# A change to a kernel

A Trainium2 kernel in raw Bass. Each change is traced through the code before it is run; then its result is given, and at the end why.

## The inputs

From the reference program:

~~~python
kernel_name = 'mk_decoder_preln_d1_seqx_r8_d90bc3'
~~~

The reference program's inputs, by name, type and shape:

~~~text
x: float32 [64, 64, 128]
ctx_1024: float32 [64, 64, 128]
L0_attn_W_DQ: float32 [128, 32]
L0_attn_b_DQ: float32 [32]
L0_attn_W_UQ: float32 [32, 1024]
L0_attn_b_UQ: float32 [1024]
L0_attn_W_DKV: float32 [128, 32]
L0_attn_b_DKV: float32 [32]
L0_attn_W_UK: float32 [32, 1024]
L0_attn_b_UK: float32 [1024]
L0_attn_W_UV: float32 [32, 1024]
L0_attn_b_UV: float32 [1024]
L0_attn_W_QR: float32 [32, 256]
L0_attn_b_QR: float32 [256]
L0_attn_W_KR: float32 [128, 32]
L0_attn_b_KR: float32 [32]
L0_attn_W_O: float32 [1024, 128]
L0_attn_b_O: float32 [128]
L0_xattn_Wg: float32 [128, 8]
L0_xattn_bg: float32 [8]
L0_xattn_W1: float32 [8, 128, 512]
L0_xattn_b1: float32 [8, 512]
L0_xattn_W2: float32 [8, 512, 128]
L0_xattn_b2: float32 [8, 128]
L0_ffn_gate_w: float32 [32, 128]
L0_ffn_gate_bias: float32 [32]
L0_ffn_w_gate: float32 [32, 64, 128]
L0_ffn_w_up: float32 [32, 64, 128]
L0_ffn_w_down: float32 [32, 128, 64]
L0_ffn_sh_gate: float32 [128, 128]
L0_ffn_sh_up: float32 [128, 128]
L0_ffn_sh_down: float32 [128, 128]
~~~

## The kernel

This version passes the check below. Parts that the changes do not touch are left out, as marked.

~~~python
import math
from contextlib import ExitStack
import concourse.bass as bass
from concourse import mybir
F32 = mybir.dt.float32
F32R = mybir.dt.float32r
U32 = mybir.dt.uint32
I32 = mybir.dt.int32
ALU = mybir.AluOpType
ACT = mybir.ActivationFunctionType
AX = mybir.AxisListType
ds = bass.ds
P = 128
T, D = 4096, 128
NT = T // P
ST = 512
NS = T // ST
TPS = ST // P
# ... lines 19 to 30 left out
E2, I2 = 32, 64
NP2 = E2 // 2
NC2 = NP2 + 1
GR, GE, TOPG = 8, 4, 4
NG = NC2 // 4 * 3 + 1
# ... lines 36 to 40 left out
FIRST_AT = dict(gather=10, cmb=11, rstd=15, pxn=(14, 3), pxT_ps=15, pxT=16, lg=17, lgS=18, back=18, sc=19, rt_a=(19, 1),
                rt_b=(20, 1), rt_c=(21, 1), rt_d=(22, 1), c_ps=22, cT=23)
# ... lines 43 to 46 left out
HEAD = dict(xn=((-12, 0), (-11, 1), (-9, 2), (-9, 3)), xT=((-7, 0),), xh=((-6, 0),), xl=((-6, 0),), kv=((-5, 0),),
# ... lines 48 to 56 left out
CTX = dict(turn=(-6, -4, -3, -2), copy=(-4, -3, -2, -1), product=(-3, -2, -1, 0), read=(-2, -1, 0, 1), back=(1, 2))
PARTS = ((0, 4), (4, 8), (8, 16), (16, 32))
def head_steps(n, names):
    return [(name, (n - offset) // TPS, part) for name in names for offset, part in HEAD[name]
            if (n - offset) % TPS == 0 and 0 <= (n - offset) // TPS < NS]
SM_SCALE = 1.0 / math.sqrt(DK + DR)
HUGE = 1e30
# ... lines 64 to 70 stand in the diff
NBG = NP2 // BG
SLOTS = dict(cmbA=-3, cmbB=-3, paggr=-2, prstd=-2, pnb=0, pxn=1, pxT_ps=3, pxT=3, fxl=4, lg=6, lgS=6, back=7, sc=8, rt_a=9,
             rt_b=10, rt_c=11, rt_d=12, c_ps=19, cT=19, accS=13, tp=14, x2=14)
FIRST = dict(cmbA=4, cmbB=4, paggr=4, pnb=5, pxn=6, pxT_ps=8, pxT=8, fxl=9, lg=10, lgS=10, back=11, sc=11, rt_a=12, rt_b=13,
             rt_c=14, rt_d=15, c_ps=19, cT=19)
def steps_at(i, p):
    steps = [(name, 1) for name, s in FIRST.items() if divmod(s, NC2) == (i, p)]
    return steps + [(name, j) for name, s in SLOTS.items() if name not in ("accS", "tp", "x2")
                    for j in [i + 1 - s // NC2] if s % NC2 == p and 2 <= j < NS]
def weighted_at():
    steps, done = {}, 0
    for n in range(NS * NC2):
        left = NS * NC2 - 1 - n
        last = max(1, done, n + 1 - min(BEHIND, left))
        steps[n], done = range(done, last), last
    assert done == NS * NC2
    return steps
def down_at():
    steps = {n: [] for n in range(NS * NC2 + LAG2)}
    for n, some in weighted_at().items():
        for m in some:
            steps[n + FAST + sum(m >= at for at in GROWN)].append(m)
# ... lines 93 to 104 stand in the diff
    def round(self, j):
        self.base, self.k = j * self.per, 0
    def done(self, ins):
        self.k += 1
        ins.then_inc(self.sem, 1)
# ... lines 110 to 112 left out
def decoder_kernel(nc, x, ctx_in, W_DQ, b_DQ, W_UQ, b_UQ, W_DKV, b_DKV, W_UK, b_UK, W_UV, b_UV, W_QR, b_QR,
# ... lines 114 to 124 left out
    cs = nc.dram_tensor("c_rows", (NS, E2, ST), F32, kind="Internal").ap()
    xs_v, ys_v = (z.rearrange("(b p t) d -> b p t d", p=P, t=TPS) for z in (xs, ys))
    with ExitStack() as stack:
# ... lines 128 to 130 left out
        bank = [stack.enter_context(nc.psum_tensor(f"bank{i}", [P, 512], F32)) for i in range(4)]
# ... lines 132 to 137 left out
        gwT = sb("gwT", [P, E2])
        gbias = sb("gbias", [P, E2])
        ident = sb("ident", [P, P])
        before = sb("before", [P, GR, GR])
        mhalf = sb("mhalf", [P, NT])
        meps = sb("meps", [P, TPS])
        spare = sb("spare", [P, 1])
# ... lines 145 to 151 left out
        with ExitStack() as outer:
# ... lines 153 to 200 left out
            ctxb = a("ctxb", [P, NS, TPS, P])
# ... lines 202 to 213 left out
            gwf = a("gwf", [E2, D])
            bo_row = a("bo_row", [1, D])
            brow, gbrow = a("brow", [1, E1]), a("gbrow", [1, E2])
# ... lines 217 to 222 left out
        bcb = a("bcb", [P, NP2, ST])
        yg = a("yg", [P, 2, TPS, 2, D])
        fxh, fxl = (a(n, [P, 2 * ST], F32R) for n in ("fxh", "fxl"))
        cT = a("cT", [P, P])
        lgS = a("lgS", [P, P])
        cw = a("cw", [P, TPS, E2])
        accS = a("accS", [P, ST])
        st6p = a("st6p", [P, TPS, 6])
        mvp = a("mvp", [P, TPS, 2])
        xnp = a("xnp", [P, TPS, D])
        xTt = a("xTt", [P, ST])
        scores = a("scores", [P, TPS, E2])
        sb_s, msk, rep = (a(n, [P, TPS, E2]) for n in ("sb_s", "msk", "rep"))
        pairs = a("pairs", [P, TPS * GR, 6])
        gsc = a("gsc", [P, TPS, GR])
        gtop = a("gtop", [P, TPS, 8])
        grep = a("grep", [P, TPS, GR])
        nb = a("nb", [P, TPS, 1])
        top8 = a("top8", [P, TPS, 8])
        csum = a("csum", [P, TPS, 1])
        with ExitStack() as st:
            h1h, h1l = (allocator(st)(n, [P, NB1, ST], F32R) for n in ("h1h", "h1l"))
        r_s = a("r_s", [P, RB2, ST])
# ... lines 246 to 253 stand in the diff
            xg = b("xg", [P, XB, TPS, D])
            with ExitStack() as turned:
                raw = allocator(turned)("raw", [P, RAWS, F1])
            yT = b("yT", [P, 2, ST])
            ysb = b("ysb", [P, 2, TPS, D])
# ... lines 259 to 261 left out
        t_s = a("t_s", [P, TB2, ST])
# ... lines 263 to 277 left out
        s_yg = [[sem(f"gathered{i}_{h}") for h in range(2)] for i in range(2)]
# ... lines 279 to 290 left out
        s_gsplit, s_gb, s_orow, s_cnt = sem("attn_weights_split"), sem("keys_low"), sem("orow"), sem("counts_read")
        s_f2ps, s_f2h, s_f2l = sem("f2_transposed"), sem("f2_high"), sem("f2_low")
        A = {n: sem("at_" + n) for n in (
            "xn xo xT xh xl kv_ps kvs kvh kv cq_ps cq k_ps kst v_ps vh s_ps max sm exp sum rden p pv pT_ps ph "
            "u_ps uh o_ps x1 bst mva eps rstd xs").split()}
# ... lines 296 to 302 stand in the diff
        s_out = sem("out_done")
        N_SMALL, N_BIAS = 16 * 7, 16 * 6
# ... lines 305 to 322 stand in the diff
            dve.memset(spare[:, :], 0.0)
        block = stack.enter_context(nc.Block())
        @block.sync
        def _(sp):
            def load_x(part):
                t = (slice(0, 8), slice(8, 16), slice(16, NT))[part]
# ... lines 329 to 345 left out
            for i in range(4, NS):
# ... lines 347 to 353 left out
            def load_raw(g):
                if g >= RAWS:
                    sp.wait_ge(s_f2ps, g - RAWS + 1)
                if g == NG - 1:
                    for n, sh in enumerate((sh_gate, sh_up, sh_down)):
                        sp.dma_start(f2_raw(g)[:, n, :], sh).then_inc(s_late, 16)
                    return
                w, e = (w_gate, w_up, w_down)[g // 4], slice(g % 4 * 8, g % 4 * 8 + 8)
# ... lines 362 to 410 left out
            def store_out(i):
                sp.wait_ge(F["x2"], i + 1)
                sp.dma_start(out_v[:, i * TPS:(i + 1) * TPS, :], x_all[:, i * TPS:(i + 1) * TPS, :]).then_inc(s_out, 16)
            def keep_c(j):
                sp.wait_ge(F["cT"], j + 1)
                for t in range(TPS):
                    sp.dma_start(cs[j][:, t * P:(t + 1) * P], cT[t * E2:(t + 1) * E2, :]).then_inc(s_cs, 16)
            def spread_c(j):
                sp.wait_ge(s_cs, 16 * TPS * (j + 1))
                rows = cs[j].rearrange("(k q) t -> q k t", q=2)
                for g in range(NBG):
                    at = slice(g * BG, (g + 1) * BG)
                    if j >= 1:
                        sp.wait_ge(F["t"], (j - 1) * NC2 + g * BG + 12)
# ... lines 425 to 443 left out
            sp.wait_ge(s_out, 16 * NS)
        @block.gpsimd
        def _(pool):
# ... lines 447 to 482 left out
            pool.affine_select(out=before[:, :, :], in_=before[:, :, :], compare_op=ALU.is_gt, fill=0.0,
                               base=0, pattern=[[1, GR], [-1, GR]], channel_multiplier=0).then_inc(s_consts, 1)
# ... lines 485 to 544 left out
            def w_high(b, part):
                if part == 0:
                    pool.wait_ge(s_w[b % WB], 48 * (b // WB + 1))
                if part == 0:
                    pool.wait_ge(B["up"], FB * (b - 1))
                if part == 1:
                    pool.wait_ge(B["dn"], FB * (b - 1))
                pool.tensor_scalar((W1h, W2h)[part][:, b % 2, :], wraw[:, b % WB, part, :], 1.0, 0.0, ALU.mult,
                                   ALU.add).then_inc(B[("w1h", "w2h")[part]], 1)
            def w2_low(b):
                pool.wait_ge(B["w2h"], b + 1)
                pool.tensor_tensor(W2l[:, b % 2, :], wraw[:, b % WB, 1, :], W2h[:, b % 2, :].bitcast(F32),
                                   ALU.subtract).then_inc(B["w2l"], 1)
            def w1_low(b):
                pool.wait_ge(B["w1h"], b + 1)
                pool.tensor_tensor(W1l[:, b % 2, :], wraw[:, b % WB, 0, :], W1h[:, b % 2, :].bitcast(F32),
                                   ALU.subtract).then_inc(B["w1l"], 1)
# ... lines 562 to 564 left out
            def gather(j, t):
                if t == 0 and j <= 2:
                    stored(min(E1 * (j + 1), NBK))
                if j >= 2 and t == 0:
                    pool.wait_ge(F["cmb"], TPS + 2 * (j - 2))
                for c in range(2):
                    pool.indirect_dma_start(
                        out=yg[:, j % 2, t, c, :], out_offset=None, in_=ys,
                        in_offset=bass.IndirectOffsetOnAxis(ap=posi[:, j * TPS + t, c:c + 1], axis=0))\
                        .then_inc(s_yg0[t] if j == 0 else s_yg[j % 2][t // 2], 16)
            def rstd(j):
                pool.wait_ge(F["pstat"], j + 1)
                pool.tensor_tensor(mvp[:, :, 1], mvp[:, :, 1], meps[:, :], ALU.add).then_inc(F["prstd"], 1)
                pool.wait_ge(F["prstd"], 2 * j + 1)
                pool.tensor_tensor(mvp[:, :, 1], mvp[:, :, 1], mhalf[:, 0:TPS], ALU.pow).then_inc(F["prstd"], 1)
            def combine(j, h):
                pool.wait_ge(s_yg[j % 2][h], 64 * ((j + 1) // 2))
                t = slice(j * TPS + 2 * h, j * TPS + 2 * h + 2)
                for c in range(2):
                    for u in (2 * h, 2 * h + 1):
                        ch.done(pool.tensor_scalar(yg[:, j % 2, u, c, :], yg[:, j % 2, u, c, :],
                                                   wts[:, j * TPS + u, c:c + 1], 0.0, ALU.mult, ALU.add))
                    ins = pool.tensor_tensor(x_all[:, t, :], x_all[:, t, :], yg[:, j % 2, 2 * h:2 * h + 2, c, :], ALU.add)
                    if c == 0:
                        ch.done(ins)
                ins.then_inc(F["cmb"], 1)
            for b in range(2, NBK):
# ... lines 592 to 596 left out
                w2_low(b)
                if 0 <= b - FIRST_AT["gather"] < TPS:
                    gather(0, b - FIRST_AT["gather"])
            for t in range(TPS):
                gather(1, t)
# ... lines 602 to 616 stand in the diff
                return act.activation(dst, src, ACT.Copy)
            for dst, b in ((wq_a, b_UQ), (wk_a, b_UK), (wv_a, b_UV)):
                act.dma_start(dst[DC:QR, :, :], b.rearrange("(o h k) -> o h k", o=1, h=H)).then_inc(s_heads, 16)
            wkv_v = wkv_f[:, :].rearrange("p (r k) -> p r k", r=2)
            for dst, src in ((wdq_f[:, 0:DC], W_DQ), (wdq_f[:, S:S + DC], W_DQ),
# ... lines 622 to 625 left out
            copy(warm[:, :], ident[:, 0:1])
# ... lines 627 to 629 left out
            copy(hq[:, :, 0:QR], heads[0]).then_inc(s_hqk, 1)
            act.wait_ge(s_hps, 3)
            act.wait_ge(s_consts, 2)
            copy(hv[:, :, :], heads[2][:, :, 0:DC])
            copy(hvb[:, :, 0:1], heads[2][:, :, DC:QR]).then_inc(s_hv, 1)
            def absorbed():
                act.wait_ge(s_gps, 1)
                copy(GA[:, :, :, :].rearrange("p k j c -> p j k c"),
                     bank[3][:, :].rearrange("p (j k c) -> p j k c", j=2, k=HP)).then_inc(s_G, 1)
                copy(kb[:, :], bank[4][:, 0:HP]).then_inc(s_G, 1)
            def spread_rows():
                act.wait_ge(s_rows, 1)
                copy(bgb[:, :], bank[0][:, 48:48 + E1]).then_inc(s_rowsS, 1)
                copy(gbias[:, :], bank[0][:, 64:64 + E2])
                copy(bT[:, :, 0:FB], bank[0][:, 0:NC1].rearrange("p (e c) -> p e c", c=FB))
                copy(bT[:, :, FB:FB + 1], bank[0][:, 192:192 + E1].unsqueeze(2))
                copy(gwT[:, :], bank[0][:, 128:128 + E2]).then_inc(s_rowsS, 1)
            def logits_out(q):
                act.wait_ge(s_lg1, q + 1)
                copy(lgT[:, q, :], bank[0][:, 0:2 * P]).then_inc(s_lgT, 1)
            def out_absorbed():
                act.wait_ge(s_ops, 1)
                copy(Nov[:, :, :], bank[5][:, 0:2 * D].rearrange("p (k d) -> p k d", k=2))
                copy(obz[:, :], bank[5][:, 2 * D:3 * D]).then_inc(s_N, 1)
            def out_bias():
                act.wait_ge(s_ops, 2)
                copy(obb[:, :], bank[0][:, 3 * D:4 * D]).then_inc(s_N, 1)
            def normalise1(m, t):
                if m >= 2 and t == 0:
                    act.wait_ge(A["xT"], m - 1)
                at = m * TPS + t
                for part, (first, _) in enumerate(PARTS):
                    if at == first:
# ... lines 663 to 667 left out
            def head(name, m, part):
# ... lines 669 to 671 left out
                if name == "xh":
                    act.wait_ge(A["xT"], m + 1)
                    if m >= 1:
                        act.wait_ge(A["cq_ps"], m)
                    copy(xnh[:, :], bank[1][:, :]).then_inc(A["xh"], 1)
# ... lines 677 to 695 left out
                if name == "vh":
# ... lines 697 to 702 left out
                    for j in range(2):
                        at = slice(j * S, (j + 1) * S)
                        ins = copy(vf[at, q, :, j, :], vp[at, :, :])
# ... lines 706 to 710 left out
            def transposed_p(n):
# ... lines 712 to 714 left out
                copy(ph[:, :], bank[6][:, :]).then_inc(A["ph"], 1)
            def values(n):
                act.wait_ge(A["u_ps"], n + 1)
                if n >= 1:
                    act.wait_ge(A["o_ps"], n)
                copy(uS[:, :, :], bank[7][:, 0:2 * P].rearrange("p (k t) -> p k t", t=P)).then_inc(A["uh"], 1)
            def sorted_high(b):
                act.wait_ge(B["xT_ps"], b + 1)
                if b >= 2:
                    act.wait_ge(B["up"], FB * (b - 1))
                copy(xh[:, b % 2, :], bank[6][:, :]).then_inc(B["xh"], 1)
            def first_weights(b, part):
                act.wait_ge(s_w[b], 48)
# ... lines 728 to 735 stand in the diff
            for n in range(-LEAD, NT + TAIL):
                if n == -8:
                    absorbed()
                for step in head_steps(n, ("vh", "kst", "kvS", "cqS", "xh", "xn")):
                    head(*step)
# ... lines 741 to 744 left out
                if n in CTX["read"]:
                    logits_out(CTX["read"].index(n))
                if n == 4:
                    out_bias()
                if 0 <= n - LAG["u"] < NT:
                    values(n - LAG["u"])
# ... lines 751 to 759 left out
                for g in TURN.get(n - 1, ()):
# ... lines 761 to 763 left out
            def y_tokens(b):
# ... lines 765 to 767 left out
                copy(ysb[:, b % 2, :, :].rearrange("p t d -> p (t d)"), bank[7][:, :]).then_inc(B["ysb"], 1)
            def normalise(j):
                act.wait_ge(F["pnb"], j + 1)
                act.wait_ge(F["pxT_ps"], j)
# ... lines 772 to 774 left out
                ins.then_inc(F["pxn"], 1)
            def prep_x(j):
                act.wait_ge(F["pxT_ps"], j + 1)
                copy(fxh[:, (j % 2) * ST:(j % 2 + 1) * ST], bank[7][:, :]).then_inc(F["fxh"], 1)
                if j >= 1:
                    copy(xTt[:, :], bank[7][:, :]).then_inc(F["xT"], 1)
            def prep_lg(j):
                act.wait_ge(F["lg"], j + 1)
                copy(lgS[:, :], bank[7][:, 0:P]).then_inc(F["lgS"], 1)
            def prep_sc(j):
                act.wait_ge(F["back"], j + 1)
                act.activation(scores[:, :, :], bank[7][:, P:P + TPS * E2].rearrange("p (t e) -> p t e", t=TPS),
                               ACT.Sigmoid).then_inc(F["sc"], 1)
            def prep_c(j):
                act.wait_ge(F["c_ps"], j + 1)
                if j >= 1:
                    act.wait_ge(s_cs, 16 * TPS * j)
                copy(cT[:, :], bank[7][:, 0:P]).then_inc(F["cT"], 1)
            for n in range(NCB + LAG1):
# ... lines 794 to 798 left out
                if c == 0:
                    for name, prep in (("pxT", prep_x), ("lgS", prep_lg), ("sc", prep_sc), ("cT", prep_c)):
# ... lines 801 to 806 left out
                act.wait_ge(B["up"], n + 1)
                if n >= NB1:
                    act.wait_ge(B["dn"], n - NB1 + 1)
# ... lines 810 to 812 left out
            def acc_out(j):
                act.wait_ge(F["dn"], (j + 1) * NC2)
                if j >= 1:
                    act.wait_ge(F["tp"], j)
                copy(accS[:, :], bank[6][:, :]).then_inc(F["accS"], 1)
            def silu(n):
                act.wait_ge(F["gate"], n + 1)
                if n >= RB2:
# ... lines 821 to 832 stand in the diff
                silu(n)
            for i in range(NS):
                for p in range(NC2):
                    n = i * NC2 + p
                    if i >= 1 and p == SLOTS["accS"]:
                        acc_out(i - 1)
                    for name, j in steps_at(i, p):
                        if name == "pxn":
                            normalise(j)
                        if name == "pxT":
                            prep_x(j)
                        if name == "lgS":
                            prep_lg(j)
                        if name == "sc":
# ... lines 847 to 856 stand in the diff
            tt, ts = dve.tensor_tensor, dve.tensor_scalar
            ch = Chain(dve, s_dchain)
            dve.memset(GB[KV:P, :, :, :].bitcast(F32), 0.0)
            dve.memset(cum[:, 0:1], 0.0)
            dve.memset(order[:, 0:1], 0.0)
# ... lines 862 to 864 left out
            def statistics(first, last):
                for t in range(first, last):
                    ins = dve.bn_stats(st6[:, t, :], x_all[:, t, :])
                ch.done(ins)
                for t in range(first, last):
                    ins = dve.bn_aggr(mv1[:, t, :], st6[:, t, :])
                ch.done(ins)
            def variance_eps(part):
                t = slice(*PARTS[part])
                ts(mv1[:, t, 1], mv1[:, t, 1], EPS, None, ALU.add).then_inc(s_stat, 1)
            def negated_mean1(part):
                dve.wait_ge(s_pow, part + 1)
                t = slice(*PARTS[part])
# ... lines 878 to 893 left out
            def keys_low():
                dve.wait_ge(s_G, 1)
                tt(GB[0:KV, :, :, :].rearrange("p k j c -> p j k c"),
                   bank[3][0:KV, :].rearrange("p (j k c) -> p j k c", j=2, k=HP),
                   GA[0:KV, :, :, :].rearrange("p k j c -> p j k c").bitcast(F32), ALU.subtract).then_inc(s_gb, 1)
            def out_bias():
                dve.wait_ge(s_small, N_SMALL)
                dve.wait_ge(s_N, 1)
                tt(obz[0:1, :], obz[0:1, :], bo_row[:, :], ALU.add).then_inc(s_orow, 1)
# ... lines 903 to 917 left out
            def reach_top(dst, values, top):
                ch.done(dve.tensor_reduce(top[:, :, :], values, AX.X, ALU.max))
                ch.done(tt(dst[:, :, :], values, top[:, :, :].to_broadcast([P, NT, E1]), ALU.is_equal))
            def first_key(dst, k):
                ch.done(tt(dst[:, :, :], dst[:, :, :], rev_b, ALU.mult))
                ch.done(dve.tensor_reduce(k[:, :, :], dst[:, :, :], AX.X, ALU.max))
            def only_first(dst, k):
                ch.done(tt(dst[:, :, :], dst[:, :, :], k[:, :, :].to_broadcast([P, NT, E1]), ALU.is_equal))
# ... lines 926 to 942 left out
            def router1_picked():
                first_key(pick2, key)
                only_first(pick2, key)
                tt(lgt[:, :, :], pick[:, :, :], pick2[:, :, :], ALU.add).then_inc(s_picked, 1)
                tt(second[:, :, :], second[:, :, :], best[:, :, :], ALU.subtract).then_inc(s_picked, 1)
            def router1_counts():
# ... lines 949 to 951 left out
                tt(pa[:, :, :].rearrange("p e t -> p (e t)"), within, cum[:, 0:E1 * NT], ALU.add).then_inc(s_cnt, 1)
# ... lines 953 to 993 left out
            def router1_weights():
# ... lines 995 to 997 left out
                ch.done(tt(wts[:, :, 1:2], wts[:, :, 0:1], second[:, :, :], ALU.mult))
# ... lines 999 to 1017 left out
            def add_out_bias(m):
                dve.wait_ge(A["xn"], m + 1)
                xr = x_all[:, m * TPS:(m + 1) * TPS, :]
                tt(xr, xr, obb[:, :].unsqueeze(1).to_broadcast([P, TPS, D]), ALU.add).then_inc(A["xo"], 1)
            def head(name, m, part):
                q = m % 2
                if name == "xl":
                    dve.wait_ge(A["xh"], m + 1)
                    tt(xnl[:, :], bank[1][:, :], xnh[:, :].bitcast(F32), ALU.subtract).then_inc(A["xl"], 1)
                if name == "kvlo":
                    dve.wait_ge(A["kvs"], m + 1)
                    at = kvS[KV:2 * KV, q, :]
                    dve.scalar_tensor_tensor(at, bank[2][KV:2 * KV, :], bkv[KV:2 * KV, :], at.bitcast(F32),
                                             ALU.add, ALU.subtract).then_inc(A["kv"], 1)
            def residual1(n):
# ... lines 1033 to 1035 left out
                tt(xr, xr, bank[0][:, 0:D], ALU.add).then_inc(A["x1"], 1)
            def scaled(m):
# ... lines 1038 to 1040 left out
                ts(xsb[:, m % SC, :], x_all[:, m, :], mva[:, m % 8, 0:1], mva[:, m % 8, 1:2],
                   ALU.subtract, ALU.mult).then_inc(A["xs"], 1)
# ... lines 1043 to 1047 left out
            def maximum(n):
# ... lines 1049 to 1056 left out
                tt(sm[:, b, :].rearrange("p (j k t) -> p j k t", j=2, k=HP), banked, top.to_broadcast([P, 2, HP, S]),
                   ALU.subtract).then_inc(A["sm"], 1)
            def first_weights_low(b, part):
                high, low = ((W1h, W1l), (W2h, W2l))[part]
                dve.wait_ge(B[("w1h", "w2h")[part]], b + 1)
                tt(low[:, b, :], wraw[:, b, part, :], high[:, b, :].bitcast(F32), ALU.subtract)\
# ... lines 1063 to 1077 stand in the diff
            for n in range(-LEAD, NT + TAIL):
                if n == -8:
                    keys_low()
                    negated_mean1(2)
                o, u, m = n - LAG["out"], n - LAG["sum"], n - LAG["xs"]
                if n == 6:
# ... lines 1084 to 1088 left out
                if 0 <= o < NT:
                    dve.wait_ge(A["x1"], o + 1)
                    dve.bn_stats(st6a[:, o % 2, :], x_all[:, o, :]).then_inc(A["bst"], 1)
                if 0 <= u < NT:
                    dve.wait_ge(A["sum"], u + 1)
                    dve.reciprocal(rden[:, u % NP, :, :], ssum[:, u % NP, :, :]).then_inc(A["rden"], 1)
                    if u >= NV:
                        dve.wait_ge(A["rden"], u + 1)
                        at = sm[:, u % NP, :].rearrange("p (h t) -> p h t", h=H)
                        tt(at, at, rden[:, u % NP, :, :].to_broadcast([P, H, S]), ALU.mult).then_inc(A["pv"], 1)
                if 0 <= o < NT:
                    dve.wait_ge(A["bst"], o + 1)
# ... lines 1101 to 1112 left out
                if n in CTX["copy"]:
                    context(CTX["copy"].index(n))
                statistics_rest(n)
                router1(n)
                if n % TPS == 0 and PB <= (n - 4) // TPS < NS:
# ... lines 1118 to 1120 left out
                for g in TURN.get(n - 2, ()):
# ... lines 1122 to 1127 left out
            def y_out(b):
                dve.wait_ge(B["dn"], FB * (b + 1))
# ... lines 1130 to 1133 left out
            def row_statistics(j, h):
                dve.wait_ge(F["cmb"], TPS + 2 * (j - 1) + h + 1)
                for t in (2 * h, 2 * h + 1):
                    ins = dve.bn_stats(st6p[:, t, :], x_all[:, j * TPS + t, :])
                ins.then_inc(F["bst"], 1)
            def aggregate(j):
                dve.wait_ge(F["bst"], TPS + 2 * j)
                dve.wait_ge(F["pxn"], j)
                for t in range(TPS):
                    ins = dve.bn_aggr(mvp[:, t, :], st6p[:, t, :])
                ins.then_inc(F["pstat"], 1)
            def negated_mean(j):
                dve.wait_ge(F["prstd"], 2 * (j + 1))
                if j >= 1:
                    dve.wait_ge(F["pxn"], j)
                dve.scalar_tensor_tensor(nb[:, :, :], mvp[:, :, 0:1], -1.0, mvp[:, :, 1:2], ALU.mult, ALU.mult)\
                    .then_inc(F["pnb"], 1)
            def low_x(j):
                dve.wait_ge(F["fxh"], j + 1)
                dve.wait_ge(F["xT"], j + 1)
                at = slice((j % 2) * ST, (j % 2 + 1) * ST)
                tt(fxl[:, at], bank[7][:, :], fxh[:, at].bitcast(F32), ALU.subtract).then_inc(F["fxl"], 1)
            def residual(j):
                dve.wait_ge(F["tp"], j + 1)
                xr = x_all[:, j * TPS:(j + 1) * TPS, :]
                tt(xr, xr, bank[7][:, :].rearrange("p (t d) -> p t d", t=TPS), ALU.add).then_inc(F["x2"], 1)
            def route_groups(j):
                dve.wait_ge(F["sc"], j + 1)
# ... lines 1162 to 1190 left out
            def route_weights(j):
# ... lines 1192 to 1196 left out
                if j >= 1:
                    dve.wait_ge(F["c_ps"], j)
                dve.scalar_tensor_tensor(cw[:, :, :], rep[:, :, :], SCALE2,
                                         csum[:, :, :].to_broadcast([P, TPS, E2]), ALU.mult, ALU.mult)\
                    .then_inc(F["cw"], 1)
            prep = dict(cmbA=lambda j: row_statistics(j, 0), cmbB=lambda j: row_statistics(j, 1), paggr=aggregate, pnb=negated_mean,
                        fxl=low_x, rt_a=route_groups, rt_b=route_rank, rt_c=route_experts, rt_d=route_weights)
            def gated(n):
                dve.wait_ge(F["act"], n + 1)
                dve.wait_ge(F["up"], n + 1)
                if n >= CB2:
                    dve.wait_ge(F["t"], n - CB2 + 1)
                tt(rc_s[:, n % CB2, :], r_s[:, n % RB2, :], bank[3 + n % 3][:, :], ALU.mult).then_inc(F["rc"], 1)
            def weighted(n):
                i, p = n // NC2, n % NC2
                if n >= TB2:
                    dve.wait_ge(F["dn"], n - TB2 + 1)
                dve.wait_ge(F["rc"], n + 1)
                if p == 0:
                    dve.tensor_copy(t_s[:, n % TB2, :], rc_s[:, n % CB2, :]).then_inc(F["t"], 1)
# ... lines 1217 to 1220 left out
                tt(t_s[:, n % TB2, :], rc_s[:, n % CB2, :], bcb[:, p - 1, :], ALU.mult).then_inc(F["t"], 1)
            def combine_first(t):
                dve.wait_ge(s_yg0[t], 32)
                for c in range(2):
                    if c == 1:
                        dve.wait_ge(F["cmb1"], t + 1)
                    xr = x_all[:, t, :]
                    dve.scalar_tensor_tensor(xr, yg[:, 0, t, c, :], wts[:, t, c:c + 1], xr, ALU.mult, ALU.add)\
                        .then_inc(F[("cmb1", "cmb")[c]], 1)
                dve.wait_ge(F["cmb"], t + 1)
                dve.bn_stats(st6p[:, t, :], x_all[:, t, :]).then_inc(F["bst"], 1)
                dve.wait_ge(F["bst"], t + 1)
                ins = dve.bn_aggr(mvp[:, t, :], st6p[:, t, :])
                if t == TPS - 1:
                    ins.then_inc(F["pstat"], 1)
            def normalise_first():
                negated_mean(0)
                for t in range(TPS):
                    ins = ts(xnp[:, t, :], x_all[:, t, :], mvp[:, t, 0:1], mvp[:, t, 1:2], ALU.subtract, ALU.mult)
                ins.then_inc(F["pxn"], 1)
            def features_first():
                dve.wait_ge(F["pxT_ps"], 1)
                dve.tensor_copy(xTt[:, :], bank[7][:, :]).then_inc(F["xT"], 1)
            def first_supertile(b, c):
                if c == 1 and 0 <= b - FIRST_AT["cmb"] < TPS:
                    combine_first(b - FIRST_AT["cmb"])
                if (b, c) == FIRST_AT["pxn"]:
# ... lines 1248 to 1254 left out
            for n in range(NCB + LAG1 + 1):
# ... lines 1256 to 1260 left out
                if c == 2 and b + 1 < NBK:
                    sorted_low(b + 1)
                dve.wait_ge(B["r"], n + 1)
                tt(h1l[:, n % NB1, :], gate_bank1(n)[:, :], h1h[:, n % NB1, :].bitcast(F32), ALU.subtract)\
                    .then_inc(B["hl"], 1)
# ... lines 1266 to 1279 stand in the diff
                    here = [(name, j) for name, j in steps_at(i, p) if name in prep]
                    for name, j in here:
                        if i == 0 or not name.startswith("rt_"):
                            prep[name](j)
                    if n >= 3:
                        gated(n)
                    if n == 5:
                        dve.wait_ge(s_y[0], 16 * ((NBK + 1) // 2))
                        dve.wait_ge(s_y[1], 16 * (NBK // 2))
                    for m in steps[n]:
                        weighted(m)
# ... lines 1291 to 1300 stand in the diff
            mm = pe.matmul
            def transpose(dst, src):
                n = src.shape[0]
                return pe.transpose(dst, src, ident[0:n, 0:n])
            def unread(where, count):
                for _ in range(count):
                    mm(where[:, 0:P], ident[:, :], ident[:, :], start=True, stop=True)
# ... lines 1308 to 1310 left out
            for n, w in enumerate((wq_a, wk_a, wv_a)):
# ... lines 1312 to 1316 left out
            for h in range(H):
                for r in range(2):
                    mm(bank[3][r * S:r * S + DC, h * S:(h + 1) * S], hk[:, h, :], hq[:, h, :], start=True, stop=True)
            pe.wait_ge(s_rope, 16 * 2)
            for h in range(H):
                for r in range(2):
                    mm(bank[3][r * S + DC:(r + 1) * S, h * S:(h + 1) * S], wqr_a[:, h, :], ident[0:QR, 0:S],
                       start=True, stop=True)
            for h in range(H):
                j, k = h // HP, h % HP
                ins = mm(bank[4][j * S:(j + 1) * S, k:k + 1], hq[:, h, :], hkb[:, h, :], start=True, stop=True)
            ins.then_inc(s_gps, 1)
            unread(bank[6], 3)
            def spread_rows():
                pe.wait_ge(s_consts, 3)
                pe.wait_ge(s_small, N_SMALL)
                for at, r in ((64, gbrow), (48, brow)):
                    mm(bank[0][:, at:at + r.shape[1]], ones_r[:, :], r[:, :], start=True, stop=True)
                transpose(bank[0][:, 0:NC1], b1f[:, :])
                transpose(bank[0][:, 192:192 + E1], b2r[:, :])
                transpose(bank[0][:, 128:128 + E2], gwf[:, :]).then_inc(s_rows, 1)
# ... lines 1338 to 1345 left out
            def logits1(q):
# ... lines 1347 to 1352 left out
                for i in range(2):
                    at = i * P
                    for t in range(TPS):
                        ins = mm(bank[0][t * DC:(t + 1) * DC, at:at + P], wg_a[:, :], cxT[:, q % 2, i, t * P:(t + 1) * P],
# ... lines 1357 to 1364 left out
            def out_absorbed():
# ... lines 1366 to 1368 left out
                for h in range(H):
                    at = slice(h % 4 * DC, (h % 4 + 1) * DC)
# ... lines 1371 to 1375 left out
            def out_bias():
# ... lines 1377 to 1379 left out
                mm(bank[0][:, 3 * D:4 * D], onesM[:, :], obz[:, :], start=True, stop=True).then_inc(s_ops, 1)
            def ranks():
# ... lines 1382 to 1385 left out
                mm(bank[0][:, NT * E1:2 * NT * E1], onesM[:, :], chosen, start=True, stop=True).then_inc(s_rank, 1)
            def three(dst, wh, wl, xh, xl, start=True, stop=True):
                mm(dst, wh, xh, start=start, stop=False)
                mm(dst, wh, xl, start=False, stop=False)
                return mm(dst, wl, xh, start=False, stop=stop)
            def blocks(ap, b):
                return ap.rearrange("p (c b s) -> p c b s", b=SPT, s=S)[:, :, b, :]
            def head(name, m, part):
                q = m % 2
                if name == "xT":
# ... lines 1396 to 1400 left out
                    ins.then_inc(A["xT"], 1)
                if name == "kv":
# ... lines 1403 to 1407 left out
                    three(bank[2][:, :], wkvh[:, :], wkvl[:, :], xnh[:, :], xnl[:, :]).then_inc(A["kv_ps"], 1)
                if name == "cq":
                    if m >= 1:
                        pe.wait_ge(A["kst"], m * HP)
                    three(bank[3][0:KR, :], wdqh[:, :], wdql[:, :], xnh[:, :], xnl[:, :]).then_inc(A["cq_ps"], 1)
# ... lines 1413 to 1427 left out
                if name == "v":
                    pe.wait_ge(A["kvh"], m + 1)
                    pe.wait_ge(A["xl"], min(m + 2, NS))
# ... lines 1431 to 1455 left out
            def values(n):
                m, t = n // TPS, n % TPS
                if t == 0:
                    pe.wait_ge(A["vh"], m + 1)
                pe.wait_ge(A["ph"], n + 1)
                if n == 0:
                    pe.wait_ge(s_N, 2)
                    pe.wait_ge(s_lgt, 2)
                if n >= 1:
                    pe.wait_ge(A["uh"], n)
                for b in range(SPT):
                    for c in range(2):
                        p_c = ph[:, :].rearrange("p (k c b s) -> p k c b s", c=2, b=SPT, s=S)[:, :, c, b, :]
                        ins = mm(blocks(bank[7][c * S:(c + 1) * S, 0:2 * P], b),
                                 vf[:, m % 2, t * SPT + b, :, :].rearrange("p j c -> p (j c)"), p_c,
                                 start=True, stop=True)
                ins.then_inc(A["u_ps"], 1)
# ... lines 1473 to 1489 left out
            def turn_f2(g):
                pe.wait_ge(s_late, 16 * (RAWS if g < RAWS else NG + 2))
                if g == 0:
                    pe.wait_ge(A["kst"], NS * HP)
                if g == 2:
                    pe.wait_ge(A["vh"], NS)
# ... lines 1496 to 1498 left out
                if ahead:
                    pe.wait_ge(s_f2l, ahead[-1] + 1)
# ... lines 1501 to 1512 left out
            for n in range(-LEAD, NT + TAIL):
# ... lines 1514 to 1517 left out
                for step in head_steps(n, ("v",) if n >= 0 else ("xT", "kv", "cq", "keys", "v")):
                    head(*step)
                if 0 <= n - LAG["u"] < NT:
                    values(n - LAG["u"])
                if 0 <= n < NT:
                    score(n)
                if n >= 0:
                    for step in head_steps(n, ("xT", "kv", "cq", "keys")):
# ... lines 1526 to 1528 left out
                if n in CTX["product"]:
                    logits1(CTX["product"].index(n))
                if n in CTX["back"]:
                    logits_back(CTX["back"].index(n))
                if n in CTX["turn"]:
                    context(CTX["turn"].index(n))
# ... lines 1535 to 1547 left out
                for g in TURN.get(n, ()):
                    turn_f2(g)
            def expert_up(n):
# ... lines 1551 to 1554 left out
                if n == 0:
                    pe.wait_ge(s_f2l, 8)
                if n == 1:
                    pe.wait_ge(A["x1"], NT)
                if n in (2, 3):
                    pe.wait_ge(s_f2l, NG - 5 + n)
                if n >= 4:
                    pe.wait_ge(B["hl"], n - 3)
                at = slice(c * P, (c + 1) * P)
                three(gate_bank1(n)[:, :], W1h[:, b % 2, at], W1l[:, b % 2, at], xh[:, b % 2, :], xl[:, b % 2, :])\
                    .then_inc(B["up"], 1)
            def expert_down(n):
                b, c = n // FB, n % FB
                if c == 0:
                    pe.wait_ge(B["w2l"], b + 1)
                    if b < 2:
                        pe.wait_ge(s_f2l, NG - 1 + b)
# ... lines 1572 to 1574 left out
                at = slice(c * P, (c + 1) * P)
                ins = three(bank[2 + b % 2][:, :], W2h[:, b % 2, at], W2l[:, b % 2, at], h1h[:, n % NB1, :],
                            h1l[:, n % NB1, :], start=(c == 0), stop=(c == FB - 1))
                ins.then_inc(B["dn"], 1)
            def to_tokens1(b):
                pe.wait_ge(B["yT"], b + 1)
                if b >= 1:
                    pe.wait_ge(B["ysb"], b)
# ... lines 1583 to 1589 stand in the diff
                n, w = i * NC2 + p, weights_of(p)
                at = slice((i % 2) * ST, (i % 2 + 1) * ST)
                xh_, xl_ = fxh[:, at], fxl[:, at]
                if p == 0:
                    pe.wait_ge(F["fxl"], i + 1)
                if n >= 3:
# ... lines 1596 to 1598 left out
                three(bank[n % 3][:, :], Gh[:, w, :], Gl[:, w, :], xh_, xl_).then_inc(F["gate"], 1)
                if n >= 3:
                    pe.wait_ge(F["rc"], n - 2)
                if n == 0:
                    pe.wait_ge(B["yT"], NBK - 1)
                three(bank[3 + n % 3][:, :], Uh[:, w, :], Ul[:, w, :], xh_, xl_).then_inc(F["up"], 1)
            def prep_x(j):
                pe.wait_ge(F["pxn"], j + 1)
                if j >= 1:
                    pe.wait_ge(F["cT"], j)
                for t in range(TPS):
                    ins = transpose(bank[7][:, t * P:(t + 1) * P], xnp[:, t, :])
                ins.then_inc(F["pxT_ps"], 1)
            def prep_logits(j):
                pe.wait_ge(F["xT"], j + 1)
                pe.wait_ge(F["fxl"], j + 1)
                for t in range(TPS):
                    ins = mm(bank[7][t * E2:(t + 1) * E2, 0:P], gwT[:, :], xTt[:, t * P:(t + 1) * P],
                             start=True, stop=True)
                ins.then_inc(F["lg"], 1)
            def prep_back(j):
                pe.wait_ge(F["lgS"], j + 1)
                transpose(bank[7][:, P:2 * P], lgS[:, :]).then_inc(F["back"], 1)
            def prep_c(j):
                pe.wait_ge(F["cw"], j + 1)
                if j >= 2:
                    pe.wait_ge(F["x2"], j - 1)
                transpose(bank[7][:, 0:P], cw[:, :, :].rearrange("p t e -> p (t e)")).then_inc(F["c_ps"], 1)
            for n in range(NCB + LAG1):
# ... lines 1628 to 1634 left out
                if c == tokens_at(b) and 0 <= b - 2 < NBK:
                    for name, read in (("pxT", "fxl"), ("pxT", "xT"), ("lgS", "lgS"), ("sc", "sc"), ("cT", "cT")):
                        if b == FIRST_AT[name]:
                            pe.wait_ge(F[read], 1)
                    to_tokens1(b - 2)
                if c == 3:
                    for name, prep in (("pxT_ps", prep_x), ("lg", prep_logits), ("back", prep_back), ("c_ps", prep_c)):
                        if b == FIRST_AT[name]:
                            pe.wait_ge(B["ysb"], b - 1)
# ... lines 1644 to 1662 stand in the diff
                    pe.wait_ge(F["x2"], j)
                if j + 2 < NS:
                    pe.wait_ge(F["sc"], j + 3)
                for t in range(TPS):
                    ins = transpose(bank[7][:, t * P:(t + 1) * P], accS[:, t * P:(t + 1) * P])
                ins.then_inc(F["tp"], 1)
# ... lines 1669 to 1672 left out
            steps = down_at()
            for i in range(NS):
                for p in range(NC2):
                    n = i * NC2 + p
                    if i >= 1 and p == SLOTS["tp"]:
                        to_tokens(i - 1)
                    for name, j in steps_at(i, p):
                        if name == "pxT_ps":
                            prep_x(j)
                        if name == "lg":
                            prep_logits(j)
                        if name == "back":
                            prep_back(j)
                        if name == "c_ps":
# ... lines 1687 to 1689 left out
                    for m in steps[n]:
                        down_product(m)
            for n in range(NS * NC2, NS * NC2 + LAG2):
                for m in steps[n]:
                    down_product(m)
            to_tokens(NS - 1)
# ... lines 1696 to 1714 left out
~~~

## The check

Each version is built for the chip and then run in the instruction-level simulator with its race detector on. The run must end, and the outputs must be finite and agree with the reference within bounds. A version can fail by a data race, a semaphore race, a deadlock, NaN or inf, wrong values, a read of memory that it has not written, or a refusal by the build. The simulator fills memory that was never written with NaN and refuses most reads of bytes that still belong to an earlier tile.

## Change 1, to the kernel above

~~~diff
--- before.py
+++ after.py
@@ -64,7 +64,7 @@
 LAG1, NB1, WB, XB, BB = 4, 6, 3, 3, 6
 LAG2, RB2, CB2, TB2 = 5, 4, 11, 8
 FAST, GROWN = 3, (8, 10)
-SPLIT, HB2, HALVES = 2, 4, range(5, 17)
+SPLIT, HB2 = 2, 4
 BEHIND, EARLY = 8, 5
 SC = 4
 BG = 2
@@ -93,12 +93,13 @@
     assert FAST + len(GROWN) == LAG2
     return steps
 def halved_at():
-    steps, k = {}, 0
+    steps = {}
     for n, some in weighted_at().items():
-        here = [m for m in some if m % NC2 in HALVES and 1 <= m // NC2 < NS - 1]
-        steps[n + SPLIT] = [(m, k + i) for i, m in enumerate(here)]
-        k += len(here)
+        steps[n + SPLIT] = list(some)
     return steps
+def lows_by(pool):
+    first = {m for m in range(NS * NC2) if (2 <= m <= 6 if m < NC2 else m % NC2 < 5)}
+    return [m for m in range(NS * NC2) if (m in first) == pool]
 class Chain:
     def __init__(self, eng, sem, per=0):
         self.eng, self.sem, self.per, self.base, self.k = eng, sem, per, 0, 0
@@ -246,8 +247,7 @@
         t_h, t_l = (a(n, [P, HB2, ST], F32R) for n in ("t_h", "t_l"))
         Gh, Gl = (a(n, [P, NC2, P], F32R) for n in ("Gh", "Gl"))
         Uh, Ul = (a(n, [P, NC2, P], F32R) for n in ("Uh", "Ul"))
-        Dn = a("Dn", [P, NC2, P])
-        Dh, Dl = (a(n, [P, len(HALVES), P], F32R) for n in ("Dh", "Dl"))
+        Dh, Dl = (a(n, [P, NC2, P], F32R) for n in ("Dh", "Dl"))
         with ExitStack() as st:
             b = allocator(st)
             W1h, W1l, W2h, W2l = (b(n, [P, 2, F1], F32R) for n in ("W1h", "W1l", "W2h", "W2l"))
@@ -296,7 +296,7 @@
         B = {n: sem("f1_" + n) for n in (
             "xT_ps xh xl up r hl dn yT yt_ps ysb w1h w1l w2h w2l").split()}
         F = {n: sem("f2_" + n) for n in (
-            "up gate act rc t th tl dn accS tp x2 cmb1 cmb bst pstat prstd pnb pxn pxT_ps fxh xT fxl lg lgS back sc cw c_ps cT "
+            "up gate act rc t th tl tlp dn accS tp x2 cmb1 cmb bst pstat prstd pnb pxn pxT_ps fxh xT fxl lg lgS back sc cw c_ps cT "
             "chain").split()}
         s_cs = sem("c_rows_out")
         s_bc = [sem(f"c_broadcast{g}") for g in range(4)]
@@ -305,18 +305,13 @@
         N_CONSTS = 9
         def f2_dst(g):
             if g < NG - 1:
-                hi, lo = ((Gh, Gl), (Uh, Ul), (Dn, None))[g // 4]
+                hi, lo = ((Gh, Gl), (Uh, Ul), (Dh, Dl))[g // 4]
                 c = g % 4 * 4
-                return [(hi[:, c:c + 4, :], lo[:, c:c + 4, :] if lo is not None else None, slice(0, 4))]
-            return [(hi[:, NP2:NC2, :], lo[:, NP2:NC2, :] if lo is not None else None, slice(n, n + 1))
-                    for n, (hi, lo) in enumerate(((Gh, Gl), (Uh, Ul), (Dn, None)))]
+                return [(hi[:, c:c + 4, :], lo[:, c:c + 4, :], slice(0, 4))]
+            return [(hi[:, NP2:NC2, :], lo[:, NP2:NC2, :], slice(n, n + 1))
+                    for n, (hi, lo) in enumerate(((Gh, Gl), (Uh, Ul), (Dh, Dl)))]
         def f2_bank(g):
             return bank[FB2[g]][:, :].rearrange("p (a b) -> p a b", a=4)
-        def f2_high_low(g):
-            if 9 <= g <= 11:
-                at = slice((g - 9) * 4, (g - 8) * 4)
-                return Dh[:, at, :], Dl[:, at, :]
-            return f2_dst(g)[0][:2]
         def f2_raw(g):
             return raw[:, g % RAWS, :].rearrange("p (a b) -> p a b", a=4)
         def apart(dve):
@@ -602,15 +597,25 @@
             for h in range(2):
                 combine(1, h)
             rstd(1)
+            halved, by_pool = halved_at(), lows_by(True)
+            def low_t(m):
+                pool.wait_ge(F["th"], m + 1)
+                if m >= HB2:
+                    pool.wait_ge(F["dn"], m - HB2 + 1)
+                pool.tensor_tensor(t_l[:, m % HB2, :], t_s[:, m % TB2, :], t_h[:, m % HB2, :].bitcast(F32), ALU.subtract)\
+                    .then_inc(F["tlp"], 1)
             for i in range(NS):
                 for p in range(NC2):
                     for name, j in steps_at(i, p):
                         if name == "prstd":
                             rstd(j)
-                    if i + 2 < NS and p % 2 == 0 and p < 8:
-                        gather(i + 2, p // 2)
-                    if i + 2 < NS and p in (8, 9):
-                        combine(i + 2, p - 8)
+                    if i + 2 < NS and p < TPS:
+                        gather(i + 2, p)
+                    if i + 2 < NS and p in (5, 6):
+                        combine(i + 2, p - 5)
+                    for m in halved.get(i * NC2 + p, ()):
+                        if m in by_pool:
+                            low_t(m)
         @block.scalar
         def _(act):
             def copy(dst, src):
@@ -728,8 +733,6 @@
                 copy((W1h, W2h)[part][:, b, :], wraw[:, b, part, :]).then_inc(B[("w1h", "w2h")[part]], 1)
             def turned_high(g):
                 act.wait_ge(s_f2ps, g + 1)
-                if 9 <= g <= 11:
-                    copy(f2_high_low(g)[0], f2_bank(g))
                 for hi, lo, part in f2_dst(g):
                     ins = copy(hi, f2_bank(g)[:, part, :])
                 ins.then_inc(s_f2h, 1)
@@ -821,12 +824,11 @@
                     act.wait_ge(F["rc"], n - RB2 + 1)
                 act.activation(r_s[:, n % RB2, :], bank[n % 3][:, :], ACT.Silu).then_inc(F["act"], 1)
             halved = halved_at()
-            def high_t(m, k):
+            def high_t(m):
                 act.wait_ge(F["t"], m + 1)
-                if k >= HB2:
-                    act.wait_ge(F["dn"], halves[k - HB2] + 1)
-                copy(t_h[:, k % HB2, :], t_s[:, m % TB2, :]).then_inc(F["th"], 1)
-            halves = [m for some in halved.values() for m, _ in some]
+                if m >= HB2:
+                    act.wait_ge(F["dn"], m - HB2 + 1)
+                copy(t_h[:, m % HB2, :], t_s[:, m % TB2, :]).then_inc(F["th"], 1)
             silu(0)
             y_tokens(NBK - 1)
             for n in range(1, EARLY):
@@ -847,10 +849,13 @@
                             prep_sc(j)
                         if name == "cT":
                             prep_c(j)
-                    for m, k in halved.get(n, ()):
-                        high_t(m, k)
+                    for m in halved.get(n, ()):
+                        high_t(m)
                     if n >= EARLY:
                         silu(n)
+            for n in range(NS * NC2, NS * NC2 + SPLIT):
+                for m in halved.get(n, ()):
+                    high_t(m)
             acc_out(NS - 1)
         @block.vector
         def _(dve):
@@ -1063,15 +1068,9 @@
                     .then_inc(B[("w1l", "w2l")[part]], 1)
             def turned_low(g):
                 dve.wait_ge(s_f2h, g + 1)
-                if g < 8 or 9 <= g <= 11:
-                    high, low = f2_high_low(g)
-                    tt(low, f2_bank(g), high.bitcast(F32), ALU.subtract).then_inc(s_f2l, 1)
-                if g == 8:
-                    dve.memset(spare[:, :], 0.0).then_inc(s_f2l, 1)
-                if g == NG - 1:
-                    for hi, lo, part in f2_dst(g)[:2]:
-                        ins = tt(lo, f2_bank(g)[:, part, :], hi.bitcast(F32), ALU.subtract)
-                    ins.then_inc(s_f2l, 1)
+                for hi, lo, part in f2_dst(g):
+                    ins = tt(lo, f2_bank(g)[:, part, :], hi.bitcast(F32), ALU.subtract)
+                ins.then_inc(s_f2l, 1)
             def sorted_low(b):
                 dve.wait_ge(B["xh"], b + 1)
                 tt(xl[:, b % 2, :], bank[6][:, :], xh[:, b % 2, :].bitcast(F32), ALU.subtract).then_inc(B["xl"], 1)
@@ -1266,14 +1265,13 @@
                 first_supertile(b, c)
             for n in range(3):
                 gated(n)
-            def low_t(m, k):
-                dve.wait_ge(F["th"], k + 1)
-                if k >= HB2:
-                    dve.wait_ge(F["dn"], halves[k - HB2] + 1)
-                tt(t_l[:, k % HB2, :], t_s[:, m % TB2, :], t_h[:, k % HB2, :].bitcast(F32), ALU.subtract)\
+            def low_t(m):
+                dve.wait_ge(F["th"], m + 1)
+                if m >= HB2:
+                    dve.wait_ge(F["dn"], m - HB2 + 1)
+                tt(t_l[:, m % HB2, :], t_s[:, m % TB2, :], t_h[:, m % HB2, :].bitcast(F32), ALU.subtract)\
                     .then_inc(F["tl"], 1)
-            steps, halved = weighted_at(), halved_at()
-            halves = [m for some in halved.values() for m, _ in some]
+            steps, halved, by_dve = weighted_at(), halved_at(), lows_by(False)
             for i in range(NS):
                 for p in range(NC2):
                     n = i * NC2 + p
@@ -1291,10 +1289,14 @@
                     for name, j in here:
                         if i >= 1 and name.startswith("rt_"):
                             prep[name](j)
-                    for m, k in halved.get(n, ()):
-                        low_t(m, k)
+                    for m in halved.get(n, ()):
+                        if m in by_dve:
+                            low_t(m)
                     if i >= 1 and p == SLOTS["x2"]:
                         residual(i - 1)
+            for n in range(NS * NC2, NS * NC2 + SPLIT):
+                for m in halved.get(n, ()):
+                    low_t(m)
             residual(NS - 1)
         @block.tensor
         def _(pe):
@@ -1583,7 +1585,7 @@
                 for t in range(TPS):
                     ins = transpose(bank[7][:, t * P:(t + 1) * P], yT[:, b % 2, t * P:(t + 1) * P])
                 ins.then_inc(B["yt_ps"], 1)
-            halves = [m for some in halved_at().values() for m, _ in some]
+            by_dve, by_pool = lows_by(False), lows_by(True)
             def weights_of(p):
                 return NP2 if p == 0 else p - 1
             def up_product(i, p):
@@ -1644,19 +1646,15 @@
                             prep(0)
             def down_product(n):
                 j, p = n // NC2, n % NC2
-                pe.wait_ge(F["t"], n + 1)
+                if n in by_pool:
+                    pe.wait_ge(F["tlp"], by_pool.index(n) + 1)
+                else:
+                    pe.wait_ge(F["tl"], by_dve.index(n) + 1)
                 if p == 0 and j >= 1:
                     pe.wait_ge(F["accS"], j)
-                if n in halves:
-                    k = halves.index(n)
-                    pe.wait_ge(F["tl"], k + 1)
-                    w = p - HALVES[0]
-                    ins = three(bank[6][:, :], Dh[:, w, :], Dl[:, w, :], t_h[:, k % HB2, :],
-                                t_l[:, k % HB2, :], start=False, stop=(p == NC2 - 1))
-                else:
-                    ins = mm(bank[6][:, :], Dn[:, weights_of(p), :], t_s[:, n % TB2, :], start=(p == 0),
-                             stop=(p == NC2 - 1))
-                ins.then_inc(F["dn"], 1)
+                w = weights_of(p)
+                three(bank[6][:, :], Dh[:, w, :], Dl[:, w, :], t_h[:, n % HB2, :], t_l[:, n % HB2, :],
+                      start=(p == 0), stop=(p == NC2 - 1)).then_inc(F["dn"], 1)
             def to_tokens(j):
                 pe.wait_ge(F["accS"], j + 1)
                 if j >= 1:
~~~

### Trace

1. The diff, hunk by hunk.
- Constants: `HALVES` is dropped; `SPLIT = 2` and `HB2 = 4` stay.
- `halved_at` lists every product m. `lows_by(pool)` splits 0..135 into a Pool set and a DVE set.
- SBUF: `Dn` goes, and `Dh`, `Dl` grow to `[P, NC2, P]`.
- Semaphores: `tlp` is added to `F`.
- `f2_dst` routes g = 8..12 to `(Dh, Dl)`; `f2_high_low` goes.
- Pool: `low_t` is added, gathers move to p = 0..3, combines to p = 5, 6.
- ACT: `turned_high` loses its extra copy; `high_t(m)` uses slot m % 4 and gets a tail loop.
- DVE: `turned_low` subtracts for every g; `low_t` is filtered by `by_dve`, with a tail loop.
- PE: `down_product` waits on `tlp` or `tl` and always calls `three`.

2. Schedule values. NC2 = 17, NS = 8, total 136. `weighted_at`: n = 0 gives m = 0; n = 1..8 give nothing; n = 9 gives m = 1; then m = n - 8 up to n = 127 (m = 119). Then n = 128 gives 120, 121; 129 gives 122, 123; and so on to 135, which gives 134, 135. `halved_at` adds 2: m = 0 at step 2, middle m at m + 10, the last pairs at 136 and 137. Down steps add 3, 4 (m >= 8) or 5 (m >= 10): m = 0 at 3, m = 1 at 12, m = 50 at 63, m = 135 at 140. The PE tail reaches 136 + 5 - 1 = 140, so nothing is dropped.

3. Are the two low sets consistent with who issues them? The Pool set is 2..6, then m % 17 < 5. Its largest is 119 + 4 = 123, at step 131, inside the Pool's loop. The unfiltered DVE tail holds 132..135, with m % 17 = 13..16, all in the DVE set. Each engine issues ascending, so `by_pool.index(n) + 1` and `by_dve.index(n) + 1` equal the count after that m. `tl` is raised only by DVE and `tlp` only by Pool, so no wait has two sources.

4. Hazards on `t_h`, `t_l`, `t_s`. ACT waits `F["t"]` >= m + 1 and `F["dn"]` >= m - 3 before writing `t_h` slot m % 4. The reader of the previous tenant is `down(m-4)`, whose completion is that count; it in turn waited for the low of m - 4, which also read `t_h`. Pool and DVE lows wait `th` >= m + 1 and the same `dn`. A slot of `t_l` passing from DVE to Pool (m = 17 after 13) is ordered by `tl`, then the matmul, then `dn` >= 14. `weighted(n)` waits `dn` >= n - 7, so slot n % 8 of `t_s` was already read by ACT and by the low writer of n - 8, because `down(n-8)` waited for it. PE no longer waits `F["t"]`, but t, th, tl/tlp chain to it. Closed.

5. Start-up: can `down(0)` at PE step 3 hang? It waits `tl` >= 1, DVE step 2, which waits `th` >= 1. `high_t(0)` comes in ACT's loop after `silu(1..4)`, and `silu(4)` needs `gate` >= 5. If PE issued gate 4 only at step 4, this would be a cycle. ACT's loop has `if n >= EARLY: silu(n)` with EARLY = 5. PE's matching lines before `steps = down_at()` are left out, as are those that issue `up_product`. The upward products 0..4 would themselves need `rc` only up to 2, which DVE's `for n in range(3): gated(n)` supplies. The printed lines show no cycle, but this one rests on omitted lines.

6. Middle trip, m = 50. `high_t(50)` at ACT step 60 waits `dn` >= 47, that is `down(46)` at PE step 59. PE step 59 needs gate 59, whose visible partner wait is `rc` >= 57 (`gated(56)`), and the low of 46 at DVE step 56. All are earlier steps.
Around an accumulator change, j = 1: `acc_out(0)` at ACT step 30 waits `dn` >= 17, `down(16)` at PE step 29. `down(17)` at step 30 waits `accS` >= 1. `high_t(21)` at ACT step 31 waits `dn` >= 18. No cycle.

7. Tail, where pairs are issued. ACT step 131, `high_t(123)`, waits `dn` >= 120, that is `down(119)` at 127 + 5 = PE step 132, one step ahead of ACT. Does PE step 132 need ACT step 131? Its up product waits `rc` >= 130, `gated(129)`, hence `silu(129)`, issued at ACT step 129. No. Likewise `high_t(125)` at 132 needs PE 133, `high_t(127)` at 133 needs PE 134, `high_t(129)` at 134 needs PE 135; each PE step needs activations three back. `high_t(131)` at 135 needs `down(127)` at PE 136, whose low is issued at DVE step 133. `weighted(135)` needs `dn` >= 128, the same event. The tail drains; `acc_out(7)` then waits 136.

8. Pool order. Do its other waits block lows that PE needs? `rstd(i+2)` at p = 15 waits `pstat` from DVE's p = 15; lows in later supertiles are at p = 10..14, before it. In the first supertile low 5 (step 15) follows `rstd(2)`. That needs `aggregate(2)` at DVE step 15, with `pxn` >= 2 from ACT step 6 and `bst` >= 8 from step 14. DVE through step 14 needs PE through 14, which needs lows 2 and 3 (Pool steps 12, 13). Low 5 is first needed at PE step 16. No cycle.
`gather(j, 0)` waits `cmb` >= 4 + 2(j - 2), the completed combine of the slot, so earlier gathers still follow its readers. Combine thresholds of 64 per round are unchanged.

9. Weights. g = 8..11 write `Dh[:, c:c+4]` and `Dl[:, c:c+4]` with c = 0, 4, 8, 12; g = 12 writes index 16 through `slice(2, 3)`. All 17 blocks have both halves, and `weights_of(p)` gives 16 for p = 0 and p - 1 otherwise. The new bank read for g = 8 comes before its `s_f2l` increment, where a memset stood, so `s_f2l` counts still total 13 and now cover the read. PE's visible reuse wait is `s_f2l` >= `ahead[-1] + 1`.

10. Legality and space. Pool's `tensor_tensor` has SBUF operands only, as the Trainium skill's PSUM page requires of GpSimd, and the form of `w2_low`. The accumulation in bank 6 keeps one `start` at p = 0 and continues by `start=False`, one open group, which meets the PSUM page's rule on `first_mm`. Bytes: old 8704 + 2 x 6144 = 20992; new 2 x 8704 = 17408, so 3584 fewer. Later buffers may shift over attention-phase memory; the allocator's lines are left out, so neither overlap nor safety is shown. Numerically every down product becomes the three-term split, which keeps the leading low parts.

11. No printed line gives a failure. The riskiest new access is Pool's write of `t_l`, closed by `pool.wait_ge(F["dn"], m - HB2 + 1)` and by PE's wait on `F["tlp"]`. Residual risks are a shifted memory overlay, then the omitted start-up order of up products. The forecast is a pass.

Verdict before the run: it passes the check (chance of passing: 77 in 100).

### Result

The version deadlocked.

~~~text
DeadlockException: Deadlock detected!
simulate(): machine quiescent with 12 timeline(s) still parked — deadlock:
  Core 0: PE waits for ACT, ACT waits for PE.
  Core 0: PE is stuck at I-12303 (Matmult, kernel.py:1390): f2_accS (Sem228) is 6 and must be >= 7. ACT I-5034 (Activation, kernel.py:622) would add 1, but comes 4 instructions after I-5028, where ACT is stuck; 1 more instruction would add to it.
  Core 0: ACT is stuck at I-5028 (Activation, kernel.py:622): f2_dn (Sem227) is 119 and must be >= 120. PE I-12305 (Matmult, kernel.py:1392) would add 1, but comes 2 instructions after I-12303, where PE is stuck; 16 more instructions would add to it.
  Core 0: PL is stuck at I-3069 (EventSemaphore, just before kernel.py:605): f2_th (Sem224) is 123 and must be >= 124. ACT I-5028 (Activation, kernel.py:622) would add 1, but ACT is stuck at it; 12 more instructions would add to it.
  Core 0: SP is stuck at I-1956 (EventSemaphore, just before kernel.py:424): f2_t (Sem223) is 126 and must be >= 128. DVE I-8089 (TensorTensor, kernel.py:1220) would add 1, but comes 3 instructions after I-8084, where DVE is stuck; 9 more instructions would add to it.
  Core 0: DVE is stuck at I-8084 (EventSemaphore, j
~~~

## Trying a fix

PE stands in `down_product(119)`: 119 = 7 * 17 opens supertile 7, so it needs `accS` >= 7, which `acc_out(6)` gives. ACT stands in `high_t(123)`, which needs `dn` >= 120, product 119 itself. `acc_out(6)` comes at ACT step 119 + 13 = 132, but weighting in pairs puts `high_t(122)` and `high_t(123)` at step 131. The change set this off by halving every product, supertile 7 included. Earlier supertiles issue one a step: only step 17i + 14 needs product 17i, after `acc_out`. `acc_out(6)` must precede `high_t(123)`. One step sooner in the last supertile suffices: it needs `dn` >= 119, which `high_t(122)` needs anyway. The Pool and SP lines wait downstream, and the DVE line is cut.

~~~diff
--- before.py
+++ after.py
@@ -837,5 +837,5 @@
                 for p in range(NC2):
                     n = i * NC2 + p
-                    if i >= 1 and p == SLOTS["accS"]:
+                    if i >= 1 and p == SLOTS["accS"] - (i == NS - 1):
                         acc_out(i - 1)
                     for name, j in steps_at(i, p):
~~~

At ACT step 131 `acc_out(6)` follows product 118 from PE step 131, whose low part is issued at step 128, and `tp` >= 6 comes from PE step 116. Product 119 can then start and free `high_t(123)`. Later pairs need PE one step ahead, and each such PE step needs activations three back, so the tail drains. The counts and memory are unchanged. What remains is a hidden fault in the unrun tail or in left-out lines; a pass is likely. Chance of passing: 88 in 100.

The patched version passed the check.

The pass confirms the cycle and the cure; the patched version was not run on a chip. The patch gives up nothing of the change: `acc_out(6)` adds only `tp` >= 6, met long before. The forecast's "needs activations three back" is too broad: PE step 133 also runs `to_tokens(6)`, whose `accS` >= 7 comes from ACT step 131. Five slots, `HB2 = 5`, would by count break the cycle as well, for 4096 bytes more per partition.

## Why change 1 failed

The rule comes from the code: a slot wait must not need a product that itself waits for an increment issued later on the waiting queue. The Trainium skill's PSUM page calls ScalarE strict FIFO and has matmuls complete in program order, so a chip would hang too (not run).

Before the change, `high_t` waited on `halves[k - HB2] + 1`, over halved products only. `HALVES = range(5, 17)` kept p = 0 to 4 out of that set, and `1 <= m // NC2 < NS - 1` kept the last supertile out.

The trace in hindsight. Step 7 asked "Does PE step 132 need ACT step 131?" and tested only the up product's `rc` wait before it answered "No". It did not apply `if p == 0 and j >= 1: pe.wait_ge(F["accS"], j)` to the first product of the last supertile.

Step 6 made that very test for j = 1, where `high_t(21)` stands one step behind `acc_out(0)`. The pairs that step 2 computed bring product 123 forward by two steps, from 133 to 131, and use up that margin. The same sum for j = 7 would have shown the cycle before the run. Step 7's "The tail drains" and step 11's "No printed line gives a failure" are therefore false of the failing version. So is step 7's "each PE step needs activations three back": PE step 133 runs `to_tokens(6)`, which needs `acc_out(6)` from ACT step 132. With `acc_out(6)` one step sooner, the patched version does drain.

To carry over. When a ring-slot wait is extended to more products, find what the awaited product itself waits for. If the same in-order queue gives that, it must be issued before the slot wait. Compare the two places wherever the schedule changes pace, here in the final supertile, and not only in a middle one.
